# A change to a kernel

A Trainium2 kernel in raw Bass. Each change is traced through the code before it is run; then its result is given, and at the end why.

## The inputs

The reference program's inputs, by name, type and shape:

~~~text
L0_attn_x: float32 [16, 256, 128]
L0_attn_W_in: float32 [128, 256]
L0_attn_conv_x_w: float32 [4, 1, 128]
L0_attn_conv_x_b: float32 [128]
L0_attn_conv_z_w: float32 [4, 1, 128]
L0_attn_conv_z_b: float32 [128]
L0_attn_W_xdbl: float32 [128, 96]
L0_attn_W_dt: float32 [64, 128]
L0_attn_inv_dt: float32 [128]
L0_attn_D: float32 [128]
L0_attn_W_out: float32 [256, 128]
L0_attn_b_out: float32 [128]
L0_ffn_Wqkv: float32 [6, 128, 3072]
L0_ffn_q_scale: float32 [6, 64]
L0_ffn_k_scale: float32 [6, 64]
L0_ffn_Wo: float32 [6, 1024, 128]
L0_ffn_ln_g: float32 [6, 128]
L0_ffn_ln_b: float32 [6, 128]
L0_ffn_W1: float32 [6, 128, 682]
L0_ffn_b1: float32 [6, 682]
L0_ffn_W2: float32 [6, 341, 128]
L0_ffn_b2: float32 [6, 128]
~~~

## The kernel

This version passes the check below. Parts that the changes do not touch are left out, as marked.

~~~python
from contextlib import ExitStack
import numpy as np
import concourse.bass as bass
from concourse import mybir
ALU = mybir.AluOpType
ACT = mybir.ActivationFunctionType
AX_X = mybir.AxisListType.X
F32 = mybir.dt.float32
F32R = mybir.dt.float32r
P = 128
BATCH, SEQ, DIM = 16, 256, 128
TOKENS = BATCH * SEQ
GB = 2
GT = GB * SEQ
GROUPS = TOKENS // GT
TILES = TOKENS // P
DEPTH, HEADS, DH, WINDOW = 6, 16, 64, 32
INNER = HEADS * DH
PAIRS = HEADS // 2
FF = int(DIM * 4 * 2 / 3)
FCH = [(0, 128), (128, 128), (256, FF - 256)]
D_STATE, DT_RANK, D_CONV = 16, 64, 4
QK_SCALE = 8.0
MASKED = -1e30
R_LOG2 = 24
NBLK = 2 * PAIRS
STEPS = PAIRS * GB
UW = 2 * P + WINDOW
# ... lines 29 to 34 stand in the diff
NSQ = 8
KUP = float(2 ** (R_LOG2 // 2))
ITEMS = DEPTH * GROUPS
CHUNKS = 8
WC = 512
W1C = FF
ROLES = ("prev2", "prev", "cur", "next")
# ... lines 42 to 67 left out
BANK_USES = [use for step in BANK_STEPS for use in step]
BANK_OF = {use[1:3]: use[3] for use in BANK_USES}
def build(nc, x_in, W_in, W_xdbl, W_dt, W_out, mvec, Wqkv, Wo, W1, W2, lvec, tabs_c, mask_c, ident_c,
          headsum_c, statepick_c, out):
    ctx = ExitStack()
    with ctx:
        def sb(name, shape, dt=F32):
            return ctx.enter_context(nc.sbuf_tensor(name, shape, dt))
        def sem(name):
            return ctx.enter_context(nc.semaphore(name))
        xT = sb("xT", [P, TOKENS])
        rot = sb("rot", [P, 2 * PAIRS, GT])
        wide = sb("wide", [P, PAIRS, GT])
        sq = sb("sq", [P, NSQ, GT])
# ... lines 82 to 96 left out
        pr = sb("pr", [P, 4, 2, UW])
        pt = sb("pt", [P, 4, 2, 2, P + WINDOW])
        rkb = sb("rkb", [P, KSLOT, GT])
        rkb_r = rkb[:, :, :].bitcast(F32R)
        xn_h = sb("xn_h", [P, GT], F32R)
        xn_l = sb("xn_l", [P, GT], F32R)
        gg = sb("gg", [P, 3, GT])
# ... lines 104 to 107 left out
        ident = sb("ident", [P, P])
# ... lines 109 to 121 left out
        mv = sb("mv", [P, NMV])
        st = rsum[:, 0:4 * TILES].rearrange("p (a t) -> p a t", t=TILES)
        eps = sb("eps", [P, 1])
        bank = [ctx.enter_context(nc.psum_tensor(f"bank{i}", [P, GT], F32)) for i in range(8)]
        k_dram = nc.dram_tensor("k_scratch", (2, 2, 4, GT), F32, kind="Internal").ap()
        s_dram = nc.dram_tensor("s_scratch", (P, TOKENS), F32, kind="Internal").ap()
        rotw = rot[:, :, :].rearrange("p a n -> p (a n)")
        wide_f = wide[:, :, :].rearrange("p a n -> p (a n)")
        vt_f = vtok[:, :, :].rearrange("p a n -> p (a n)")
        mx = bank[1][:, UW:UW + 4].rearrange("p (t i) -> p t i", t=2)
        xtok = rotw[:, 0:TOKENS].rearrange("p (t c) -> p t c", c=DIM)
# ... lines 133 to 139 stand in the diff
        w_out = ab[:, 1, 1, 0:2 * P]
        PADW = SEQ + D_CONV - 1
# ... lines 142 to 154 stand in the diff
        ln0_mean = sem("ln0_mean")
        ln0_sq = sem("ln0_sq")
        ln0_var = sem("ln0_var")
        ln0_rstd = sem("ln0_rstd")
        ln0_xn = sem("ln0_xn")
        ln0_tr = sem("ln0_tr")
        ln0_xT = sem("ln0_xT")
        consts_made = sem("consts_made")
# ... lines 163 to 171 stand in the diff
        w_hi, w_lo = sem("w_hi"), sem("w_lo")
        lv_ok, lvq_ok = sem("lv_ok"), sem("lvq_ok")
        x_hi, x_split = sem("x_hi"), sem("x_split")
        swap_in = [sem(f"swap_in_{r}") for r in range(2)]
        qk_proj, qk_sq, qk_mul, qk_rot = sem("qk_proj"), sem("qk_sq"), sem("qk_mul"), sem("qk_rot")
        sq_part, sq_clamp, r_ln, r_exp = (sem(n) for n in ("sq_part", "sq_clamp", "r_ln", "r_exp"))
        k_kept = sem("k_kept")
        kb_in = [sem(f"kb_in_{r}") for r in range(KSLOT)]
        v_proj, v_sb = sem("v_proj"), sem("v_sb")
        rq_T, rq_sb = sem("rq_T"), sem("rq_sb")
        k_norm = sem("k_norm")
        sc_ps, sc_max, sc_bias, p_exp, p_rden, p_norm, p_T, p_Tsb, o_ps, o_sb = (
            sem(n) for n in ("sc_ps", "sc_max", "sc_bias", "p_exp", "p_rden", "p_norm", "p_T", "p_Tsb", "o_ps", "o_sb"))
        at_out, at_add = sem("at_out"), sem("at_add")
        xs_in = sem("xs_in")
        f_cen, f_xc, f_sq, f_var, f_ln, f_rstd, f_xn, f_gb, f_hi, f_split = (
            sem(f"f_{n}") for n in ("cen", "xc", "sq", "var", "ln", "rstd", "xn", "gb", "hi", "split"))
        f_g, f_gcp, f_gelu, f_a, f_h, f_dn, f_add = (sem(f"f_{n}") for n in ("g", "gcp", "gelu", "a", "h", "dn", "add"))
# ... lines 190 to 196 stand in the diff
                    g_mul, g_T, g_out]
        block = ctx.enter_context(nc.Block())
        def held(eng, n):
            if not isinstance(n, int):
                eng.to_reg(n)
            return n
        class Bases:
            def __init__(self, eng, it, credited, plain=()):
                if isinstance(it, int):
                    self.n = {m: it * m + CREDIT for m in credited}
                    self.z = {m: it * m for m in plain}
                else:
                    self.n = {m: eng.snap(it * m + CREDIT) for m in credited}
                    self.z = {m: eng.snap(it * m) for m in plain}
        def use_bank(kind, i):
            return bank[BANK_OF[kind, i]]
        def group_of(role, o):
            return o[ROLES.index(role)]
        def flow(eng, turn, credited, plain=()):
            def bases(it):
                return Bases(eng, it, credited, plain)
            def layer(l):
                with eng.Fori(0, 2) as h:
                    for k in range(2):
                        g = eng.snap(h * 2 + k)
                        it = eng.snap(h * 2 + (l * GROUPS + (2 + k)))
                        turn(bases(it), (-2, -1, 0, 1), k, (g, eng.snap(g + 1), eng.snap(g + 4)),
# ... lines 224 to 227 left out
            with eng.Fori(0, DEPTH - 1) as l:
                layer(l)
                for k, kind in enumerate(("load", "T0", "T1", "T2")):
                    turn(bases(eng.snap(l * GROUPS + (6 + k))), (-2, -1, 0, 1), k % 2,
                         ((4 + k) % GROUPS, (5 + k) % GROUPS, k % GROUPS), kind, l)
# ... lines 233 to 236 left out
            turn(bases(ITEMS), (-2, -1, None, None), 0, (6, 7, None), "", l)
            turn(bases(ITEMS + 1), (-2, None, None, None), 1, (7, None, None), "", l)
        def head_scale(t, p, b):
            m = p % 4 // 2
            return t[:, p // 4, 2 * b:2 * b + 2, p % 2, 2 * m:2 * m + 2]
        def three_pass(eng, o, wh, wl, ah, al):
# ... lines 243 to 248 stand in the diff
            return ap.rearrange("p (b t) -> p b t", b=GB)
        def qk_chunk(t, a):
            return t[:, :, :].rearrange("p (r a) c -> p r (a c)", r=2)[:, :, 2 * P * a:2 * P * a + 2 * P]
        def chunk_views(c):
            if c in (0, 2, 3, 4):
                a = max(c - 1, 0)
                return (raw[:, c % 2, :].rearrange("p (r n) -> p r n", r=2), qk_chunk(wqk_h, a), qk_chunk(wqk_l, a))
            if c in (1, 5):
                cols = slice(WC * (c // 5), WC * (c // 5) + WC)
                return raw[:, c % 2, :], wv_h[:, cols], wv_l[:, cols]
            cols = slice(FF * (c - 6), FF * (c - 6) + FF)
            return raw[:, c % 2, 0:FF], w1_h[:, cols], w1_l[:, cols]
        @block.sync
        def _(sp_e):
            sp_e.dma_start(xtok, x_in.rearrange("b (t p) c -> p (b t) c", p=P)).then_inc(xtok_in, 16)
            for dst, src in ((ident[:, :], ident_c), (w_in, W_in), (mv[:, :], mvec),
                             (w_xdbl, W_xdbl), (w_dt[0:DT_RANK, :], W_dt),
                             (w_out[:, :].rearrange("p (t c) -> p t c", t=2), W_out.rearrange("(t p) c -> p t c", p=P)),
                             (statepick[0:96, :, :], statepick_c), (lv_all[:, :], lvec),
# ... lines 268 to 276 stand in the diff
                    sp_e.wait_ge(w_lo, done)
                if c in (0, 2, 3, 4):
                    a = max(c - 1, 0)
                    for r in range(2):
                        cols = slice(INNER * r + 2 * P * a, INNER * r + 2 * P * a + 2 * P)
                        sp_e.dma_start(raw[:, c % 2, 2 * P * r:2 * P * r + 2 * P],
                                       Wqkv[bass.ds(layer, 1), :, cols].rearrange("l p n -> p (l n)"))\
                            .then_inc(raw_in[c % 2], 16)
                elif c in (1, 5):
                    c0 = 2 * INNER + WC * (c // 5)
                    sp_e.dma_start(raw[:, c % 2, :], Wqkv[bass.ds(layer, 1), :, c0:c0 + WC].rearrange("l p n -> p (l n)"))\
                        .then_inc(raw_in[c % 2], 16)
                else:
                    c0 = FF * (c - 6)
                    sp_e.dma_start(raw[:, c % 2, 0:FF], W1[bass.ds(layer, 1), :, c0:c0 + FF].rearrange("l p n -> p (l n)"))\
                        .then_inc(raw_in[c % 2], 16)
            def load_wo(layer):
                sp_e.dma_start(wo[:, :, :], Wo[bass.ds(layer, 1), :, :].rearrange("l (t p) c -> p (l t) c", p=P))\
# ... lines 295 to 300 left out
            def turn(n, o, par, gs, kind, l):
# ... lines 302 to 304 left out
                def swap(j, q):
                    made = held(sp_e, n16 + (16 * q + j + 1))
                    sp_e.wait_ge(qk_mul, made)
# ... lines 308 to 328 left out
                def shift(q):
# ... lines 330 to 332 left out
                    sp_e.dma_start(seqs(xs)[0:64], src[0:64]).then_inc(xs_in, 16)
                    sp_e.dma_start(seqs(xs)[64:128, :, 1:SEQ], src[64:128, :, 0:SEQ - 1]).then_inc(xs_in, 16)
# ... lines 335 to 360 left out
            sp_e.wait_ge(f_add, ITEMS + CREDIT)
# ... lines 362 to 364 left out
            with sp_e.Fori(0, GROUPS) as g:
                sp_e.wait_ge(g_out, g + 1 + CREDIT)
                sp_e.dma_start(ov[:, bass.ds(g * 4, 4), :], xtok[:, bass.ds(g * 4, 4), :]).then_inc(out_dma, 16)
            sp_e.wait_ge(out_dma, 16 * GROUPS)
        @block.tensor
        def _(pe):
            pe.wait_ge(consts_in, 16 * NCONST)
            pe.wait_ge(ln0_xn, 1)
            for t in range(TILES):
                if t >= 16 and t % 4 == 0:
                    pe.wait_ge(ln0_xT, t // 4 - 3)
                mm = pe.transpose(bank[t // 4 % 4][:, t % 4 * P:t % 4 * P + P], xtok[:, t, :], ident[:, :])
# ... lines 377 to 407 stand in the diff
                chunk0 = pe.snap((l + 1) * CHUNKS) if kind in ("T0", "T1", "T2") else None
                def free_bank(k):
                    reader = {"qk": (qk_sq, n16, 16), "rqT": (rq_sb, n2, 2), "wo": (at_add, n1, 1), "cen": (f_xc, n1, 1),
                              "var": (f_ln, n1, 1), "g": (f_gcp, n3, 3), "a": (f_h, n3, 3), "dn": (f_add, n1, 1)}
                    before = dict(zip(ROLES, (-3 if prev2 is not None else None, prev2, prev, cur)))
                    for b in range(k - 1, k - 1 - len(BANK_USES), -1):
                        role, what, i, bk = BANK_USES[b]
                        q = group_of(role, o) if b >= 0 else before[role]
                        if bk == BANK_USES[k][3] and q is not None:
                            read, base, per = reader[what]
                            pe.wait_ge(read, base + (q * per + i + 1))
                            return
                def q_norms(h, q, bk):
# ... lines 421 to 423 left out
                    for t in range(4):
                        mm = pe.transpose(bk[:, t * P:t * P + P], rsum[:, t * P:t * P + P], ident[:, :])
                    mm.then_inc(rq_T, 1)
                def project(j, q, bk):
                    if j == 0:
                        pe.wait_ge(x_split, n1 + (q + 1))
# ... lines 430 to 432 left out
                    three_pass(pe, bk[:, :], wqk_h[:, blk, :], wqk_l[:, blk, :],
                               xh[:, 1 - par, :, :].rearrange("p b t -> p (b t)"),
                               xl[:, 1 - par, :, :].rearrange("p b t -> p (b t)")).then_inc(qk_proj, 1)
# ... lines 436 to 452 left out
                def square_sums(k, q):
                    pe.wait_ge(qk_sq, n16 + (16 * q + 4 * k + 4))
                    if k % 2 == 0:
                        pe.wait_ge(sq_clamp, n2 + (2 * q + k // 2))
# ... lines 457 to 460 left out
                    mm.then_inc(sq_part, 1)
                def scores(s):
# ... lines 463 to 470 left out
                    for half, c, k0 in SCORE_TILES:
                        part = slice(64 * (half % 2), 64 * (half % 2) + 64)
# ... lines 473 to 502 left out
                def project_out(c, q):
                    if c == 0 and kind in ("start", "T2"):
                        pe.wait_ge(wo_in, 16 if kind == "start" else pe.snap(l * 16 + 32))
# ... lines 506 to 516 left out
                def up(half, c, q, bk):
# ... lines 518 to 523 left out
                    three_pass(pe, bk[0:cn, :], w1_h[:, cols], w1_l[:, cols], xn_h[:, :], xn_l[:, :]).then_inc((f_a, f_g)[half], 1)
                def down(c, q):
                    cn = FCH[c][1]
                    if c == 0 and kind == "first":
                        pe.wait_ge(w2_in, l * 32 + 32 if isinstance(l, int) else pe.snap(l * 32 + 32))
# ... lines 529 to 575 left out
            with pe.Fori(0, GROUPS) as g:
                pe.wait_ge(g_mul, g + 1 + CREDIT)
                pe.wait_ge(g_out, g + CREDIT)
                for t in range(4):
                    mm = pe.transpose(bank[0][:, t * P:t * P + P], ab[:, 1, 0, t * P:t * P + P], ident[:, :])
                mm.then_inc(g_T, 1)
        @block.scalar
        def _(act):
            act.wait_ge(ln0_mean, 1)
            act.activation(xsq, xtok, ACT.Square).then_inc(ln0_sq, 1)
            act.wait_ge(ln0_var, 1)
            act.activation(st[:, 2, :], st[:, 1, :], ACT.Ln).then_inc(link["act"], 1)
            act.wait_ge(link["act"], 1)
# ... lines 589 to 618 stand in the diff
                landed = held(act, total * layer + due if isinstance(layer, int) else act.snap(layer * total + due))
                settle(act)
                act.wait_ge(raw_in[c % 2], landed)
                src, hi, _ = chunk_views(c)
                act.activation(hi, src, ACT.Copy).then_inc(w_hi, 1)
            def turn(n, o, par, gs, kind, l):
                prev2, prev, cur, nxt = o
                n1, n2, n3, n4, n8, n16 = (n.n[k] for k in (1, 2, 3, 4, 8, 16))
                nl = act.snap(l + 1) if kind in ("T0", "T2") else None
                def square(j, q):
                    act.wait_ge(qk_mul, n16 + (16 * q + j + 1))
                    if j % 4 == 0 and (cur is not None or j >= 8):
                        act.wait_ge(sq_part, n4 + (4 * q + j // 4 - 1))
                    act.activation(sq[:, j % NSQ, :], use_bank("qk", j)[:, :], ACT.Square).then_inc(qk_sq, 1)
                def probabilities(s):
# ... lines 634 to 638 left out
                    for i in range(2):
                        for t in range(2):
                            cs = slice(0, P) if t == 0 else slice(P, UW)
                            ins = act.activation(pr[:, s % 4, i, cs], sm[:, s % 2, i, cs], ACT.Exp,
                                                 bias=nb[:, s, t, i:i + 1], scale=head_scale(rq, p, b)[:, t, i:i + 1],
                                                 accum_out=den[:, s, t, i:i + 1])
                    ins.then_inc(p_exp, 1)
                def copy_outputs(p, q):
# ... lines 647 to 649 left out
                    act.activation(wide[:, p, :], bank[3][:, :], ACT.Copy).then_inc(o_sb, 1)
                def copy_v(i, q):
                    c, b = i // 2, i % 2
                    act.wait_ge(v_proj, n8 + (8 * q + i + 1))
                    act.activation(vtok[:, 2 * b:2 * b + 2, c * VW:c * VW + VW],
                                   bank[3][:, :].rearrange("p (t c) -> p t c", t=2), ACT.Copy).then_inc(v_sb, 1)
                def norms(h, q, ln):
                    if q is not None:
                        act.wait_ge(sq_clamp, n2 + (2 * q + h + 1))
                        act.activation(rsum[:, :], rsum[:, :], ACT.Ln, scale=float(2 ** R_LOG2)).then_inc(r_ln, 1)
                    if ln is not None:
                        act.wait_ge(f_var, n1 + (ln + 1))
                        act.activation(xs, use_bank("var", 0)[:, :], ACT.Ln, bias=eps[:, 0:1]).then_inc(f_ln, 1)
                    if q is not None:
                        act.wait_ge(r_ln, n2 + (2 * q + h + 1))
                        act.activation(rsum[:, :], rsum[:, :], ACT.Exp, scale=-0.5).then_inc(r_exp, 1)
                    if ln is not None:
                        act.wait_ge(f_ln, n1 + (ln + 1))
                        act.activation(xs, xs, ACT.Exp, scale=-0.5).then_inc(f_rstd, 1)
                def gate(c, q):
                    cn = FCH[c][1]
                    act.wait_ge(f_g, n3 + (3 * q + c + 1))
                    act.activation(gg[0:cn, c, :], use_bank("g", c)[0:cn, :], ACT.Identity,
                                   bias=lv[0:cn, V_B1G + c:V_B1G + c + 1]).then_inc(f_gcp, 1)
                def gelu(q):
                    for c in range(3):
                        cn = FCH[c][1]
                        act.wait_ge(f_gcp, n3 + (3 * q + c + 1))
                        act.activation(gg[0:cn, c, :], gg[0:cn, c, :], ACT.Gelu).then_inc(f_gelu, 1)
# ... lines 679 to 684 left out
                for s in range(16):
# ... lines 686 to 695 left out
                    if s == 7 and prev is not None:
                        act.wait_ge(f_cen, n1 + (prev + 1))
                        act.activation(xs, use_bank("cen", 0)[:, :], ACT.Square).then_inc(f_sq, 1)
                        act.activation(xn, use_bank("cen", 0)[:, :], ACT.Copy).then_inc(f_xc, 1)
# ... lines 700 to 710 left out
                        split_high(nl, 7)
                    if nxt is not None:
                        square(s, nxt)
                    if s == 10 and prev is not None:
                        act.wait_ge(f_gb, n1 + (prev + 1))
                        act.activation(xn_h[:, :], xn, ACT.Copy).then_inc(f_hi, 1)
# ... lines 717 to 723 stand in the diff
                act.wait_ge(f_add, DEPTH * GROUPS + CREDIT)
                act.wait_ge(g_mul, g + CREDIT)
                act.activation(ab[:, 0, 0, :], xT[:, bass.ds(g * GT, GT)], ACT.Silu).then_inc(g_silu, 1)
        @block.gpsimd
# ... lines 728 to 739 stand in the diff
                z128, z256 = n.z[128], n.z[256]
                def normalise(e, q):
                    count = held(pool, n16 + (16 * q + e + 1))
                    settle(pool)
                    pool.wait_ge(p_rden, count)
                    for i in range(2):
                        for t in range(2):
                            cs = slice(0, P) if t == 0 else slice(P, UW)
                            ins = pool.tensor_scalar(pr[:, e % 4, i, cs], pr[:, e % 4, i, cs],
                                                     rden[:, e, t, i:i + 1], 1.0, ALU.mult, ALU.mult)
                    ins.then_inc(p_norm, 1)
                def rotate(j, q):
                    pool.wait_ge(swap_in[j % 2], z256 + (256 * q + 32 * (j // 2) + 32))
                    pool.wait_ge(qk_mul, n16 + (16 * q + j + 1))
                    pool.tensor_tensor(rot[:, PAIRS * (j % 2) + j // 2, :], ab[:, j % 2, 0, :], swp[:, j % 2, :],
                                       ALU.add).then_inc(qk_rot, 1)
                def scale_k(p, q):
                    pool.wait_ge(kb_in[p % KSLOT], z128 + (128 * q + 32 * (p // KSLOT) + 32))
                    pool.wait_ge(qk_rot, n16 + (16 * q + 2 * p + 2))
                    pool.tensor_tensor(rot[:, PAIRS + p, :], rot[:, PAIRS + p, :], rkb[:, p % KSLOT, :], ALU.mult)\
                        .then_inc(k_norm, 1)
                def normed(q):
# ... lines 762 to 768 left out
                    pool.tensor_tensor(xn, xn, xs, ALU.mult).then_inc(f_xn, 1)
# ... lines 770 to 773 left out
                def low(q):
                    pool.wait_ge(f_hi, n1 + (q + 1))
                    pool.tensor_tensor(xn_l[:, :], xn, xn_h[:, :].bitcast(F32), ALU.subtract).then_inc(f_split, 1)
# ... lines 777 to 796 left out
        def _(dve):
            chain = [0]
            def linked(ins):
                chain[0] += 1
                ins.then_inc(link["dve"], 1)
# ... lines 802 to 805 left out
            for pad in (pad_x, pad_z):
                dve.memset(pad[:, :, 0:1], 0.0)
                dve.memset(pad[:, :, 1 + SEQ:PADW], 0.0)
            dve.wait_ge(xtok_in, 16)
            linked(dve.tensor_reduce(st[:, 0, :], xtok, AX_X, ALU.add))
            linked(dve.tensor_scalar(st[:, 1, :], st[:, 0, :], 1.0 / DIM, None, ALU.mult))
            dve.tensor_tensor(xtok, xtok, st[:, 1, :].unsqueeze(2).to_broadcast([P, TILES, DIM]), ALU.subtract)\
                .then_inc(ln0_mean, 1)
            dve.wait_ge(ln0_sq, 1)
            linked(dve.tensor_reduce(st[:, 0, :], xsq, AX_X, ALU.add))
            dve.tensor_scalar(st[:, 1, :], st[:, 0, :], 1.0 / DIM, 1e-5, ALU.mult, ALU.add).then_inc(ln0_var, 1)
            dve.wait_ge(ln0_rstd, 1)
            dve.tensor_tensor(xtok, xtok, st[:, 3, :].unsqueeze(2).to_broadcast([P, TILES, DIM]), ALU.mult)\
                .then_inc(ln0_xn, 1)
            for q in range(GROUPS):
                dve.wait_ge(ln0_tr, q + 1)
                dve.tensor_copy(xT[:, q * GT:q * GT + GT], bank[q % 4][:, :]).then_inc(ln0_xT, 1)
            dve.wait_ge(consts_in, 16 * NCONST)
            dve.tensor_scalar(center_w[:, :], ident[:, :], 1.0 / DIM, None, ALU.subtract)
            dve.tensor_copy(pick_B[0:96, :, :], statepick[0:96, 0:D_STATE, :])
            dve.tensor_copy(pick_C[0:96, :, :], statepick[0:96, D_STATE:2 * D_STATE, :])
# ... lines 827 to 885 stand in the diff
                dve.wait_ge(w_hi, made)
                src, hi, lo = chunk_views(c)
                dve.tensor_tensor(lo, src, hi.bitcast(F32), ALU.subtract).then_inc(w_lo, 1)
            def layer_tables(layer):
                base = layer * 2 if isinstance(layer, int) else dve.snap(layer * 2)
                dve.tensor_copy(lvq[:, :], lv_all[:, bass.ds(layer * NVEC + V_QS, 2)]).then_inc(lvq_ok, 1)
                dve.wait_ge(lvq_ok, base + 1)
                for i, (c, up) in enumerate(((0, 1.0), (0, 1.0), (1, KUP), (1, KUP))):
                    ins = dve.tensor_scalar(ltab[:, i, :], tab[:, i, :], lvq[:, c:c + 1], up, ALU.mult, ALU.mult)
                ins.then_inc(lvq_ok, 1)
                dve.wait_ge(lvq_ok, base + 2)
            def layer_vectors(layer):
                dve.tensor_copy(lv[:, :], lv_all[:, bass.ds(layer * NVEC, NVEC)]).then_inc(lv_ok, 1)
                dve.wait_ge(lv_ok, layer + 1)
            def split_high_x(g, buf):
                src = seqs(xT[:, bass.ds(g * GT, GT)])
                dve.tensor_copy(xh[0:64, buf, :, :], src[0:64])
                dve.tensor_copy(xh[64:128, buf, :, 1:SEQ], src[64:128, :, 0:SEQ - 1]).then_inc(x_hi, 1)
            def split_low_x(g, buf, count, half):
                src = seqs(xT[:, bass.ds(g * GT, GT)])
                if half == 0:
                    dve.wait_ge(x_hi, count)
                    dve.tensor_tensor(xl[0:64, buf, :, :], src[0:64], xh[0:64, buf, :, :].bitcast(F32), ALU.subtract)
                else:
                    dve.tensor_tensor(xl[64:128, buf, :, 1:SEQ], src[64:128, :, 0:SEQ - 1],
                                      xh[64:128, buf, :, 1:SEQ].bitcast(F32), ALU.subtract).then_inc(x_split, 1)
            def turn(n, o, par, gs, kind, l):
# ... lines 913 to 916 left out
                def products(j, q):
                    dve.wait_ge(qk_proj, n16 + (16 * q + j + 1))
                    if cur is not None or j >= 2:
                        dve.wait_ge(qk_rot, n16 + (16 * q + j - 1))
                    for i in range(2):
                        ins = dve.tensor_tensor(seqs(ab[:, j % 2, i, :]), seqs(use_bank("qk", j)[:, :]),
                                                ltab[:, 2 * (j % 2) + i:2 * (j % 2) + i + 1, :]
                                                .to_broadcast([P, GB, SEQ]), ALU.mult)
                    ins.then_inc(qk_mul, 1)
                def scale_q(h, q):
# ... lines 927 to 930 left out
                    dve.tensor_scalar(nrq[:, h, :, :, :], src, -up, None, ALU.mult).then_inc(rq_sb, 1)
                def residual(q):
                    dve.wait_ge(at_out, n4 + (4 * q + 4))
                    dst = xT[:, bass.ds(gs[1] * GT, GT)]
                    dve.tensor_tensor(dst, dst, use_bank("wo", 0)[:, :], ALU.add).then_inc(at_add, 1)
# ... lines 936 to 943 left out
                def copy_probs(e, q):
# ... lines 945 to 948 left out
                    dve.tensor_copy(pt[:, e % 4, :, :, 0:P],
                                    bank[2][:, :].rearrange("p (i t c) -> p i t c", i=2, t=2)).then_inc(p_Tsb, 1)
                def maxima(s):
# ... lines 952 to 957 left out
                    for i in range(2):
                        for t in range(2):
                            cs = slice(0, P) if t == 0 else slice(P, UW)
                            ins = dve.tensor_tensor_reduce(sm[:, s % 2, i, cs], bank[i][:, cs], mask[:, cs],
                                                           1.0, -3e38, ALU.add, ALU.max, mx[:, t, i:i + 1])
                    ins.then_inc(sc_max, 1)
# ... lines 964 to 966 left out
                    dve.tensor_tensor(nb[:, s, :, :], mx, head_scale(nrq, p, b), ALU.mult).then_inc(sc_bias, 1)
                def clamp(h, q):
                    dve.wait_ge(sq_part, n4 + (4 * q + 2 * h + 2))
# ... lines 970 to 972 left out
                    dve.tensor_scalar(rsum[:, :], bank[7][:, :], 1e-24, None, ALU.max).then_inc(sq_clamp, 1)
                def gated(c, q):
# ... lines 975 to 977 left out
                    dve.scalar_tensor_tensor(gg[0:cn, c, :], use_bank("a", c)[0:cn, :], lv[0:cn, V_B1A + c:V_B1A + c + 1],
                                             gg[0:cn, c, :], ALU.add, ALU.mult).then_inc(f_h, 1)
# ... lines 980 to 1043 left out
            with dve.Fori(0, GROUPS) as g:
                dve.wait_ge(g_silu, g + 1)
                dve.wait_ge(g_T, g + CREDIT)
                dve.tensor_tensor(ab[:, 1, 0, :], ab[:, 0, 0, :], rotw[:, bass.ds(TOKENS + g * GT, GT)], ALU.mult)\
                    .then_inc(g_mul, 1)
                dve.wait_ge(g_T, g + 1 + CREDIT)
                dst = rotw[:, bass.ds(g * GT, GT)]
                dve.tensor_tensor(dst, dst, bank[0][:, :], ALU.add).then_inc(g_out, 1)
def constants():
# ... lines 1053 to 1058 left out
    scale = (base[None, :] ** power[:, None]).astype(np.float32)
# ... lines 1060 to 1068 left out
    wide = np.arange(P + WINDOW)[None, :] - WINDOW
# ... lines 1070 to 1114 left out
~~~

## The check

Each version is built for the chip and then run in the instruction-level simulator with its race detector on. The run must end, and the outputs must be finite and agree with the reference within bounds. A version can fail by a data race, a semaphore race, a deadlock, NaN or inf, wrong values, a read of memory that it has not written, or a refusal by the build. The simulator fills memory that was never written with NaN and refuses most reads of bytes that still belong to an earlier tile.

## Change 1, to the kernel above

~~~diff
--- before.py
+++ after.py
@@ -29,6 +29,7 @@
 V_QS, V_KS, V_G, V_B, V_B2, V_B1A, V_B1G, NVEC = 0, 1, 2, 3, 4, 5, 8, 11
 M_CXW, M_CZW, M_CXB, M_CZB, M_DT2, M_D, M_BO, NMV = 0, 4, 8, 9, 10, 11, 12, 13
 CREDIT = 1
+NH = 4
 VW = INNER // 4
 QUADS = PAIRS // 2
 KSLOT = 2
@@ -133,7 +134,8 @@
         xsq = rotw[:, TOKENS:2 * TOKENS].rearrange("p (t c) -> p t c", c=DIM)
         statepick = vt_f[:, 0:32 * P].rearrange("p (n c) -> p n c", c=P)
         pick_B, pick_C = wqk_h, wqk_l
-        xd_h, xd_l = rkb_r[0:96, 0, :], rkb_r[0:96, 1, :]
+        xd_h = (rkb_r[0:96, 0, :], xn_h[0:96, :])
+        xd_l = (rkb_r[0:96, 1, :], xn_l[0:96, :])
         w_in = ab[:, 0, 0, 0:2 * P]
         w_xdbl = ab[:, 0, 1, 0:DT_RANK + 2 * D_STATE]
         w_dt = ab[:, 1, 0, 0:P]
@@ -142,13 +144,16 @@
         pad_x = sm[:, 0, :, 0:PADW]
         pad_z = sm[:, 1, :, 0:PADW]
         ct = [rot[:, i, :] for i in range(4)]
-        u, z_act, xd, delta, du, acc, yy, dtmp = (rot[:, 4 + i, :] for i in range(8))
-        dA = [rot[:, 12 + i, :] for i in range(2)]
-        dBu = [rot[:, 14 + i, :] for i in range(2)]
-        hst = [wide[:, i, :] for i in range(2)]
-        hC = [wide[:, 2 + i, :] for i in range(2)]
-        sp = [wide[:, 4 + i, :] for i in range(2)]
-        s_out = wide[:, 6, :]
+        u, z_act, delta, du = ([rot[:, i, :], rot[:, i + 1, :]] for i in (4, 6, 9, 11))
+        xd, yy = rot[:, 8, :], rot[:, 13, :]
+        sp = [rot[:, 14 + i, :] for i in range(2)]
+        hst = [wide[:, i, :] for i in range(NH)]
+        hC = [wide[:, NH + i, :] for i in range(4)]
+        s_out = gg[:, 2, :]
+        dA = [sq[:, i, :] for i in range(4)]
+        dBu = [sq[:, 4 + i, :] for i in range(4)]
+        B_sb = [pr[:, i, :, 0:SEQ] for i in range(2)]
+        C_sb = [gg[:, i, :] for i in range(2)]
         consts_in = sem("consts_in")
         xtok_in = sem("xtok_in")
         link = {e: sem(f"{e}_link") for e in ("dve", "act")}
@@ -163,9 +168,9 @@
         m_proj, m_pad, m_conv, m_silu, m_xdbl, m_xd = (sem(f"m_{n}") for n in ("proj", "pad", "conv", "silu", "xdbl", "xd"))
         m_dt, m_soft, m_soft2, m_softl, m_delta, m_B, m_C = (
             sem(f"m_{n}") for n in ("dt", "soft", "soft2", "softl", "delta", "B", "C"))
-        m_dA, m_dBu, m_scan, m_hC, m_acc, m_y, m_s, m_sout, m_sdma = (
-            sem(f"m_{n}") for n in ("dA", "dBu", "scan", "hC", "acc", "y", "s", "sout", "sdma"))
-        m_x, m_cv, m_rl, m_du = (sem(f"m_{n}") for n in ("x", "cv", "rl", "du"))
+        m_Bs, m_Cs, m_dA, m_dBu, m_scan, m_hC, m_acc, m_y, m_s, m_sout, m_sdma = (
+            sem(f"m_{n}") for n in ("Bs", "Cs", "dA", "dBu", "scan", "hC", "acc", "y", "s", "sout", "sdma"))
+        m_cv, m_rl, m_du = (sem(f"m_{n}") for n in ("cv", "rl", "du"))
         m_xh, m_xsplit = sem("m_xh"), sem("m_xsplit")
         raw_in = [sem(f"raw_in_{r}") for r in range(2)]
         wo_in, w2_in = sem("wo_in"), sem("w2_in")
@@ -190,7 +195,7 @@
         s_in = sem("s_in")
         g_silu, g_mul, g_T, g_out, out_dma = (sem(n) for n in ("g_silu", "g_mul", "g_T", "g_out", "out_dma"))
         NCONST = 11
-        credited = [m_sout, m_conv, m_s, m_sdma, x_hi, x_split, qk_proj, qk_sq, qk_mul, qk_rot, sq_part, sq_clamp,
+        credited = [x_hi, x_split, qk_proj, qk_sq, qk_mul, qk_rot, sq_part, sq_clamp,
                     r_ln, r_exp, v_proj, v_sb, rq_T, rq_sb, k_norm, sc_ps, sc_max, sc_bias,
                     p_exp, p_rden, p_norm, p_T, p_Tsb, o_ps, o_sb, at_out, at_add, f_cen, f_xc, f_sq, f_var,
                     f_ln, f_rstd, f_xn, f_gb, f_hi, f_split, f_g, f_gcp, f_gelu, f_a, f_h, f_dn, f_add,
@@ -243,6 +248,17 @@
             eng.matmul(o, wh, ah, start=True, stop=False)
             eng.matmul(o, wl, ah, start=False, stop=False)
             return eng.matmul(o, wh, al, start=False, stop=True)
+        def after(eng, what, g, per, k):
+            if not isinstance(g, int):
+                eng.wait_ge(what, eng.snap(g * per + k))
+            elif g * per + k > 0:
+                eng.wait_ge(what, g * per + k)
+        def state_groups(eng, group):
+            group(0, 0, True)
+            with eng.Fori(0, (GROUPS - 2) // 2) as h:
+                group(eng.snap(h * 2 + 1), 1, True)
+                group(eng.snap(h * 2 + 2), 0, True)
+            group(GROUPS - 1, 1, False)
         def settle(eng):
             eng.wait_ge(consts_made, 1)
         def seqs(ap):
@@ -268,9 +284,9 @@
                              (tab[:, :, :], tabs_c), (mask[:, :], mask_c), (headsum[:, :, :], headsum_c)):
                 sp_e.dma_start(dst, src).then_inc(consts_in, 16)
             with sp_e.Fori(0, GROUPS) as g:
-                sp_e.wait_ge(m_sout, g + 1 + CREDIT)
+                sp_e.wait_ge(m_sout, g + 1)
                 sp_e.dma_start(s_dram[:, bass.ds(g * GT, GT)], s_out).then_inc(m_sdma, 16)
-            sp_e.wait_ge(m_sdma, 16 * GROUPS + CREDIT)
+            sp_e.wait_ge(m_sdma, 16 * GROUPS)
             def load_chunk(layer, c):
                 done = sp_e.snap(layer * CHUNKS + (c - 1)) if not isinstance(layer, int) else layer * CHUNKS + c - 1
                 if not isinstance(layer, int) or done > 0:
@@ -377,31 +393,59 @@
                 if t % 4 == 3:
                     mm.then_inc(ln0_tr, 1)
             pe.wait_ge(ln0_xT, GROUPS)
-            with pe.Fori(0, GROUPS) as g:
-                pe.wait_ge(m_x, g + 1)
-                pe.wait_ge(m_sout, g + CREDIT)
-                pe.matmul(bank[0][:, :], w_in[:, 0:P], dtmp, start=True, stop=True).then_inc(m_proj, 1)
-                pe.matmul(bank[1][:, :], w_in[:, P:2 * P], dtmp, start=True, stop=True).then_inc(m_proj, 1)
-                pe.wait_ge(m_silu, g * 2 + 1)
-                pe.matmul(bank[2][0:96, :], w_xdbl, u, start=True, stop=True).then_inc(m_xdbl, 1)
-                pe.wait_ge(m_xd, g + 1)
-                pe.matmul(bank[3][:, :], w_dt[0:DT_RANK, :], xd[0:DT_RANK, :], start=True, stop=True).then_inc(m_dt, 1)
-                pe.wait_ge(m_xsplit, g + 1)
+            def prelude(part, g, par):
+                if part == "proj":
+                    for i in range(2):
+                        after(pe, m_pad, g, 2, i - 1)
+                        pe.matmul(bank[i][:, :], w_in[:, i * P:i * P + P], xT[:, bass.ds(g * GT, GT)], start=True,
+                                  stop=True).then_inc(m_proj, 1)
+                if part == "xdbl":
+                    after(pe, m_silu, g, 2, 1)
+                    after(pe, m_xsplit, g, 1, 0)
+                    pe.matmul(bank[2][0:96, :], w_xdbl, u[par], start=True, stop=True).then_inc(m_xdbl, 1)
+                if part == "dt":
+                    after(pe, m_xd, g, 1, 1)
+                    after(pe, m_soft, g, 1, 0)
+                    after(pe, m_rl, g, 1, 0)
+                    pe.matmul(bank[3][:, :], w_dt[0:DT_RANK, :], xd[0:DT_RANK, :], start=True, stop=True)\
+                        .then_inc(m_dt, 1)
+            def add_state(n, g):
+                after(pe, m_hC, g, D_STATE, n + 1)
+                if n == 0:
+                    after(pe, m_y, g, 1, 0)
+                pe.matmul(bank[7][:, :], ident[:, :], hC[n % 4], start=(n == 0), stop=(n == D_STATE - 1)).then_inc(m_acc, 1)
+            def state_out(g, par):
+                after(pe, m_y, g, 1, 1)
+                after(pe, m_sout, g, 1, 0)
+                pe.matmul(bank[6][:, :], w_out[:, 0:P], yy, start=True, stop=False)
+                pe.matmul(bank[6][:, :], w_out[:, P:2 * P], z_act[par], start=False, stop=True).then_inc(m_s, 1)
+            def group(g, par, more):
+                before = g - 1 if isinstance(g, int) else pe.snap(g - 1)
+                following = g + 1 if isinstance(g, int) else pe.snap(g + 1)
+                after(pe, m_xsplit, g, 1, 1)
                 for n in range(D_STATE):
-                    if n >= 2:
-                        pe.wait_ge(m_dBu, g * D_STATE + n - 1)
-                    pe.matmul(bank[4 + n % 2][:, :], pick_B[0:96, n, :], xd_h, start=True, stop=False)
-                    pe.matmul(bank[4 + n % 2][:, :], pick_B[0:96, n, :], xd_l, start=False, stop=True).then_inc(m_B, 1)
-                    if n >= 2:
-                        pe.wait_ge(m_hC, g * D_STATE + n - 1)
-                    pe.matmul(bank[6 + n % 2][:, :], pick_C[0:96, n, :], xd_h, start=True, stop=False)
-                    pe.matmul(bank[6 + n % 2][:, :], pick_C[0:96, n, :], xd_l, start=False, stop=True).then_inc(m_C, 1)
-                pe.wait_ge(m_y, g + 1)
-                pe.wait_ge(m_silu, g * 2 + 2)
-                pe.matmul(bank[2][:, :], w_out[:, 0:P], yy, start=True, stop=False)
-                pe.matmul(bank[2][:, :], w_out[:, P:2 * P], z_act, start=False, stop=True).then_inc(m_s, 1)
+                    after(pe, m_Bs, g, D_STATE, n)
+                    pe.matmul(bank[4][:, :], pick_B[0:96, n, :], xd_h[par], start=True, stop=False)
+                    pe.matmul(bank[4][:, :], pick_B[0:96, n, :], xd_l[par], start=False, stop=True).then_inc(m_B, 1)
+                    after(pe, m_Cs, g, D_STATE, n)
+                    pe.matmul(bank[5][:, :], pick_C[0:96, n, :], xd_h[par], start=True, stop=False)
+                    pe.matmul(bank[5][:, :], pick_C[0:96, n, :], xd_l[par], start=False, stop=True).then_inc(m_C, 1)
+                    if n >= 3:
+                        add_state(n - 3, g)
+                    elif not isinstance(g, int) or g > 0:
+                        add_state(n + 13, before)
+                    if n == 4 and (not isinstance(g, int) or g > 0):
+                        state_out(before, 1 - par)
+                    if more and n in (1, 8, 11):
+                        prelude({1: "proj", 8: "xdbl", 11: "dt"}[n], following, 1 - par)
+            for part in ("proj", "xdbl", "dt"):
+                prelude(part, 0, 0)
+            state_groups(pe, group)
+            for n in (13, 14, 15):
+                add_state(n, GROUPS - 1)
+            state_out(GROUPS - 1, 1)
             pe.wait_ge(consts_made, 1)
-            pe.wait_ge(m_sout, GROUPS + CREDIT)
+            pe.wait_ge(m_sout, GROUPS)
             def turn(n, o, par, gs, kind, l):
                 prev2, prev, cur, nxt = o
                 n1, n2, n3, n4, n8, n16 = (n.n[k] for k in (1, 2, 3, 4, 8, 16))
@@ -589,30 +633,58 @@
             act.activation(st[:, 3, :], st[:, 2, :], ACT.Exp, scale=-0.5).then_inc(ln0_rstd, 1)
             act.wait_ge(consts_in, 16 * NCONST)
             act.wait_ge(consts_made, 1)
-            with act.Fori(0, GROUPS) as g:
-                for i, pad in enumerate((pad_x, pad_z)):
-                    act.wait_ge(m_proj, g * 2 + (i + 1))
-                    act.wait_ge(m_conv, g * 2 + CREDIT)
-                    act.activation(pad[:, :, 1:1 + SEQ], seqs(bank[i][:, :]), ACT.Copy).then_inc(m_pad, 1)
-                for i, o in enumerate((u, z_act)):
-                    act.wait_ge(m_conv, g * 2 + (i + 1) + CREDIT)
-                    act.wait_ge(m_s, g + CREDIT)
-                    act.activation(o, ct[i], ACT.Silu).then_inc(m_silu, 1)
-                act.preload_act_table_set("natural_log_exp_and_others")
-                act.wait_ge(m_dt, g + 1)
-                act.activation(sp[0], bank[3][:, :], ACT.Abs, bias=mv[:, M_DT2:M_DT2 + 1]).then_inc(m_soft, 1)
-                act.wait_ge(m_soft, g + 1)
-                act.activation(sp[1], sp[0], ACT.Exp, scale=-1.0).then_inc(m_soft2, 1)
-                act.wait_ge(m_soft2, g + 1)
-                act.activation(sp[0], sp[1], ACT.Ln, bias=1.0).then_inc(m_softl, 1)
-                act.wait_ge(m_delta, g + 1)
+            def prelude(part, g, par):
+                if part == "pads":
+                    for i, pad in enumerate((pad_x, pad_z)):
+                        after(act, m_proj, g, 2, i + 1)
+                        after(act, m_conv, g, 2, i - 1)
+                        act.activation(pad[:, :, 1:1 + SEQ], seqs(bank[i][:, :]), ACT.Copy).then_inc(m_pad, 1)
+                if part == "silu":
+                    after(act, m_y, g, 1, -1)
+                    after(act, m_s, g, 1, -1)
+                    for i, o in enumerate((u[par], z_act[par])):
+                        after(act, m_conv, g, 2, i + 1)
+                        act.activation(o, ct[i], ACT.Silu).then_inc(m_silu, 1)
+                    act.preload_act_table_set("natural_log_exp_and_others")
+                if part == "xd":
+                    after(act, m_xdbl, g, 1, 1)
+                    after(act, m_dt, g, 1, 0)
+                    act.activation(xd[0:96, :], bank[2][0:96, :], ACT.Copy).then_inc(m_xd, 1)
+                    act.activation(xd_h[par], bank[2][0:96, :], ACT.Copy).then_inc(m_xh, 1)
+                if part == "soft":
+                    after(act, m_dt, g, 1, 1)
+                    after(act, m_delta, g, 1, 0)
+                    act.activation(sp[0], bank[3][:, :], ACT.Abs, bias=mv[:, M_DT2:M_DT2 + 1]).then_inc(m_soft, 1)
+                    after(act, m_soft, g, 1, 1)
+                    act.activation(sp[1], sp[0], ACT.Exp, scale=-1.0).then_inc(m_soft2, 1)
+                    after(act, m_soft2, g, 1, 1)
+                    act.activation(sp[0], sp[1], ACT.Ln, bias=1.0).then_inc(m_softl, 1)
+            def state_out(g):
+                after(act, m_s, g, 1, 1)
+                after(act, m_sdma, g, 16, 0)
+                act.activation(s_out, bank[6][:, :], ACT.Identity, bias=mv[:, M_BO:M_BO + 1]).then_inc(m_sout, 1)
+            def group(g, par, more):
+                before = g - 1 if isinstance(g, int) else act.snap(g - 1)
+                following = g + 1 if isinstance(g, int) else act.snap(g + 1)
+                after(act, m_delta, g, 1, 1)
                 for n in range(D_STATE):
-                    if n >= 2:
-                        act.wait_ge(m_scan, g * D_STATE + (n - 1))
-                    act.activation(dA[n % 2], delta, ACT.Exp, scale=-float(n + 1)).then_inc(m_dA, 1)
-                act.wait_ge(m_s, g + 1 + CREDIT)
-                act.wait_ge(m_sdma, g * 16 + CREDIT)
-                act.activation(s_out, bank[2][:, :], ACT.Identity, bias=mv[:, M_BO:M_BO + 1]).then_inc(m_sout, 1)
+                    after(act, m_B, g, D_STATE, n + 1)
+                    after(act, m_dBu, g, D_STATE, n - 1)
+                    act.activation(B_sb[n % 2], seqs(bank[4][:, :]), ACT.Copy).then_inc(m_Bs, 1)
+                    after(act, m_scan, g, D_STATE, n - 3)
+                    act.activation(seqs(dA[n % 4])[:, :, 1:SEQ], seqs(delta[par])[:, :, 1:SEQ], ACT.Exp,
+                                   scale=-float(n + 1)).then_inc(m_dA, 1)
+                    after(act, m_C, g, D_STATE, n + 1)
+                    after(act, m_hC, g, D_STATE, n - 1)
+                    act.activation(C_sb[n % 2], bank[5][:, :], ACT.Copy).then_inc(m_Cs, 1)
+                    if n == 5 and (not isinstance(g, int) or g > 0):
+                        state_out(before)
+                    if more and n in (2, 7, 9, 12):
+                        prelude({2: "pads", 7: "silu", 9: "xd", 12: "soft"}[n], following, 1 - par)
+            for part in ("pads", "silu", "xd", "soft"):
+                prelude(part, 0, 0)
+            state_groups(act, group)
+            state_out(GROUPS - 1)
             def split_high(layer, c):
                 total = 112 if c % 2 == 0 else 80
                 due = {0: 32, 2: 64, 4: 96, 6: 112, 1: 16, 3: 48, 5: 64, 7: 80}[c]
@@ -717,7 +789,7 @@
             act.preload_act_table_set("natural_log_exp_and_others")
             for c in range(CHUNKS):
                 if c == 0:
-                    act.wait_ge(m_sout, GROUPS + CREDIT)
+                    act.wait_ge(m_sout, GROUPS)
                 split_high(0, c)
             flow(act, turn, (1, 2, 3, 4, 8, 16))
             with act.Fori(0, GROUPS) as g:
@@ -728,12 +800,24 @@
         def _(pool):
             for i, c in enumerate(credited):
                 pool.memset(credit[:, i:i + 1], 0.0).then_inc(c, CREDIT)
-            with pool.Fori(0, GROUPS) as g:
-                for n in range(1, D_STATE):
-                    pool.wait_ge(m_hC, g * D_STATE + (n + 1))
-                    if n > 1:
-                        pool.wait_ge(m_acc, g * (D_STATE - 1) + (n - 1))
-                    pool.tensor_tensor(acc, hC[0] if n == 1 else acc, hC[n % 2], ALU.add).then_inc(m_acc, 1)
+            def weigh(n, g, par):
+                after(pool, m_scan, g, D_STATE, n + 1)
+                after(pool, m_Cs, g, D_STATE, n + 1)
+                after(pool, m_acc, g, D_STATE, n - 3)
+                pool.tensor_tensor(hC[n % 4], hst[n % NH], C_sb[n % 2], ALU.mult).then_inc(m_hC, 1)
+            def group(g, par, more):
+                before = g - 1 if isinstance(g, int) else pool.snap(g - 1)
+                after(pool, m_du, g, 1, 1)
+                for n in range(D_STATE):
+                    after(pool, m_Bs, g, D_STATE, n + 1)
+                    after(pool, m_scan, g, D_STATE, n - 3)
+                    pool.tensor_tensor(seqs(dBu[n % 4]), seqs(du[par]), B_sb[n % 2], ALU.mult).then_inc(m_dBu, 1)
+                    if n >= 1:
+                        weigh(n - 1, g, par)
+                    elif not isinstance(g, int) or g > 0:
+                        weigh(D_STATE - 1, before, 1 - par)
+            state_groups(pool, group)
+            weigh(D_STATE - 1, GROUPS - 1, 1)
             def turn(n, o, par, gs, kind, l):
                 prev2, prev, cur, nxt = o
                 n1, n2, n8, n16 = (n.n[k] for k in (1, 2, 8, 16))
@@ -827,59 +911,64 @@
             dve.tensor_scalar(mv[:, M_DT2:M_DT2 + 1], mv[:, M_DT2:M_DT2 + 1], 2.0, None, ALU.mult).then_inc(consts_made, 1)
             dve.wait_ge(consts_made, 1)
             dve.wait_ge(ln0_xT, GROUPS)
-            with dve.Fori(0, GROUPS) as g:
-                g16 = dve.snap(g * D_STATE)
-                dve.wait_ge(m_s, g + CREDIT)
-                dve.tensor_copy(dtmp, xT[:, bass.ds(g * GT, GT)]).then_inc(m_x, 1)
-                for i, (pad, w0, b0) in enumerate(((pad_x, M_CXW, M_CXB), (pad_z, M_CZW, M_CZB))):
-                    dve.wait_ge(m_pad, g * 2 + (i + 1))
-                    dve.tensor_scalar(seqs(ct[2 + i]), pad[:, :, 0:SEQ], mv[:, w0:w0 + 1], mv[:, b0:b0 + 1],
-                                      ALU.mult, ALU.add).then_inc(m_cv, 1)
-                    for k in range(1, D_CONV):
+            for i in range(4):
+                dve.memset(seqs(dA[i])[:, :, 0:1], 0.0)
+            def prelude(part, g, par):
+                if part[:4] == "conv":
+                    i, k0 = int(part[4]), int(part[5])
+                    pad, w0, b0 = ((pad_x, M_CXW, M_CXB), (pad_z, M_CZW, M_CZB))[i]
+                    if k0 == 0:
+                        after(dve, m_pad, g, 2, i + 1)
+                        dve.tensor_scalar(seqs(ct[2 + i]), pad[:, :, 0:SEQ], mv[:, w0:w0 + 1], mv[:, b0:b0 + 1],
+                                          ALU.mult, ALU.add).then_inc(m_cv, 1)
+                        after(dve, m_silu, g, 2, i - 1)
+                    for k in (1,) if k0 == 0 else (2, 3):
                         src, dst = (ct[2 + i], ct[i]) if k % 2 else (ct[i], ct[2 + i])
-                        dve.wait_ge(m_cv, g * 6 + (i * 3 + k))
+                        after(dve, m_cv, g, 6, i * 3 + k)
                         ins = dve.scalar_tensor_tensor(seqs(dst), pad[:, :, k:k + SEQ], mv[:, w0 + k:w0 + k + 1],
                                                        seqs(src), ALU.mult, ALU.add)
                         ins.then_inc(m_cv if k < D_CONV - 1 else m_conv, 1)
-                dve.wait_ge(m_xdbl, g + 1)
-                dve.tensor_copy(xd[0:96, :], bank[2][0:96, :]).then_inc(m_xd, 1)
-                dve.wait_ge(m_xd, g + 1)
-                dve.tensor_copy(xd_h, xd[0:96, :]).then_inc(m_xh, 1)
-                dve.wait_ge(m_xh, g + 1)
-                dve.tensor_tensor(xd_l, xd[0:96, :], xd_h.bitcast(F32), ALU.subtract).then_inc(m_xsplit, 1)
-                dve.wait_ge(m_dt, g + 1)
-                dve.wait_ge(m_soft, g + 1)
-                dve.tensor_scalar(delta, bank[3][:, :], mv[:, M_DT2:M_DT2 + 1], 0.0, ALU.add, ALU.max).then_inc(m_rl, 1)
-                dve.wait_ge(m_softl, g + 1)
-                dve.wait_ge(m_rl, g + 1)
-                dve.tensor_tensor(delta, delta, sp[0], ALU.add).then_inc(m_delta, 1)
-                dve.wait_ge(m_delta, g + 1)
-                dve.tensor_tensor(du, delta, u, ALU.mult).then_inc(m_du, 1)
-                dve.wait_ge(m_du, g + 1)
-                def emit(n):
-                    dve.wait_ge(m_C, g16 + (n + 1))
-                    dve.wait_ge(m_scan, g16 + (n + 1))
-                    if n >= 2:
-                        dve.wait_ge(m_acc, g * (D_STATE - 1) + max(1, n - 2))
-                    dve.tensor_tensor(hC[n % 2], hst[n % 2], bank[6 + n % 2][:, :], ALU.mult).then_inc(m_hC, 1)
+                if part == "xlow":
+                    after(dve, m_xh, g, 1, 1)
+                    dve.tensor_tensor(xd_l[par], bank[2][0:96, :], xd_h[par].bitcast(F32), ALU.subtract)\
+                        .then_inc(m_xsplit, 1)
+                if part == "relu":
+                    after(dve, m_dt, g, 1, 1)
+                    after(dve, m_soft, g, 1, 1)
+                    dve.tensor_scalar(delta[par], bank[3][:, :], mv[:, M_DT2:M_DT2 + 1], 0.0, ALU.add, ALU.max)\
+                        .then_inc(m_rl, 1)
+                if part == "delta":
+                    after(dve, m_softl, g, 1, 1)
+                    after(dve, m_rl, g, 1, 1)
+                    dve.tensor_tensor(delta[par], delta[par], sp[0], ALU.add).then_inc(m_delta, 1)
+                    after(dve, m_delta, g, 1, 1)
+                    dve.tensor_tensor(du[par], delta[par], u[par], ALU.mult).then_inc(m_du, 1)
+            def skip(g, par):
+                after(dve, m_acc, g, D_STATE, D_STATE)
+                after(dve, m_s, g, 1, 0)
+                dve.scalar_tensor_tensor(yy, u[par], mv[:, M_D:M_D + 1], bank[7][:, :], ALU.mult, ALU.add).then_inc(m_y, 1)
+            PARTS = {3: ("conv00",), 4: ("conv02",), 5: ("conv10",), 6: ("conv12",), 10: ("xlow",), 12: ("relu",),
+                     14: ("delta",)}
+            def group(g, par, more):
+                before = g - 1 if isinstance(g, int) else dve.snap(g - 1)
+                following = g + 1 if isinstance(g, int) else dve.snap(g + 1)
                 for n in range(D_STATE):
-                    dve.wait_ge(m_B, g16 + (n + 1))
-                    if n >= 2:
-                        dve.wait_ge(m_hC, g16 + (n - 1))
-                    dve.tensor_tensor(dBu[n % 2], du, bank[4 + n % 2][:, :], ALU.mult).then_inc(m_dBu, 1)
-                    if n >= 1:
-                        emit(n - 1)
-                    dve.wait_ge(m_dBu, g16 + (n + 1))
-                    dve.wait_ge(m_dA, g16 + (n + 1))
-                    for b in range(GB):
-                        cs = slice(b * SEQ, b * SEQ + SEQ)
-                        ins = dve.tensor_tensor_scan(hst[n % 2][:, cs], dA[n % 2][:, cs], dBu[n % 2][:, cs], 0.0,
-                                                     ALU.mult, ALU.add)
-                    ins.then_inc(m_scan, 1)
-                emit(D_STATE - 1)
-                dve.wait_ge(m_acc, (g + 1) * (D_STATE - 1))
-                dve.scalar_tensor_tensor(yy, u, mv[:, M_D:M_D + 1], acc, ALU.mult, ALU.add).then_inc(m_y, 1)
-            dve.wait_ge(m_sout, GROUPS + CREDIT)
+                    after(dve, m_dA, g, D_STATE, n + 1)
+                    after(dve, m_dBu, g, D_STATE, n + 1)
+                    after(dve, m_hC, g, D_STATE, n - 3)
+                    dve.tensor_tensor_scan(hst[n % NH], dA[n % 4], dBu[n % 4], 0.0,
+                                           ALU.mult, ALU.add).then_inc(m_scan, 1)
+                    if n == 2 and (not isinstance(g, int) or g > 0):
+                        skip(before, 1 - par)
+                    if more:
+                        for part in PARTS.get(n, ()):
+                            prelude(part, following, 1 - par)
+            for n in sorted(PARTS):
+                for part in PARTS[n]:
+                    prelude(part, 0, 0)
+            state_groups(dve, group)
+            skip(GROUPS - 1, 1)
+            dve.wait_ge(m_sout, GROUPS)
             def split_low(layer, c):
                 made = held(dve, layer * CHUNKS + c + 1 if isinstance(layer, int) else dve.snap(layer * CHUNKS + (c + 1)))
                 settle(dve)
~~~

### Trace

1. The hunks in order.
- NH = 4 is added.
- xd_h and xd_l become pairs: rkb_r slots plus xn_h and xn_l.
- State buffers move. u, z_act, delta and du are doubled in rot 4..7 and 9..12, xd is rot 8, yy rot 13, sp rot 14..15. hst is wide 0..3, hC wide 4..7, dA sq 0..3, dBu sq 4..7, B_sb pr 0..1, C_sb gg 0..1, s_out gg 2.
- m_Bs and m_Cs are added, m_x goes, and m_sout, m_conv, m_s, m_sdma leave `credited`.
- `after` and `state_groups` are new.
- Sync drops CREDIT.
- PE is pipelined: banks 0, 1 projection, 2 xdbl, 3 dt, 4 B, 5 C, 6 output, 7 accumulator.
- ACT copies B and C to SBUF; Pool makes dBu and hC; DVE scans once over 512 columns.
- Final waits lose CREDIT.

2. Group walk. TOKENS is 4096, GT 512, GROUPS 8. `group(0, 0, True)`, then h = 0, 1, 2 gives 1..6, then `group(GROUPS - 1, 1, False)` is 7. Parity is g % 2 throughout, so `1 - par` is right for both neighbours. Preludes run for 0 outside and for 1..7 as `following`; each runs once.

3. Bank 4 and B_sb. PE waits m_Bs >= 16g+n before B(n), so copy n-1 has read bank 4. ACT waits m_B >= 16g+n+1, then m_dBu >= 16g+n-1, so dBu(n-2) has left B_sb[n % 2]. At g=1, n=0 the last wait is 15, which is dBu(14) of group 0, slot 0. Bank 5 and C_sb follow the same pattern with m_Cs and m_hC >= 16g+n-1. Both close.

4. The rings of four. dA(n) waits m_scan >= 16g+n-3, that is scan n-4, the last reader of its slot. Pool's dBu uses the same count. `weigh(n)` waits m_acc >= 16g+n-3, so add_state(n-4) has read hC[n % 4]. The scan waits m_hC >= 16g+n-3, so weigh(n-4) has read hst[n % NH]. For g=0, n=3 every count is 0 and skipped; at n=4 it is 1. Since 16 is a multiple of 4, slots continue over groups.

5. Does one scan over 512 columns leak sequence 0 into sequence 1? `dve.memset(seqs(dA[i])[:, :, 0:1], 0.0)` zeroes columns 0 and 256, and ACT writes only `[:, :, 1:SEQ]`. At column 256 the state becomes 0*h + dBu, a reset. No state-phase writer touches those columns again. The Trainium skill says a same-engine read after write on VectorE needs more than the queue. Here the memsets precede the prelude's waits on m_cv, incremented by later DVE instructions, and intervening DVE work, before the first scan. Closed.

6. Is everything read also written? B_sb is `pr[:, i, :, 0:SEQ]`, shape [128, 2, 256], written whole from seqs(bank[4]) and read by Pool with that same view. Pool reads du, B_sb, hst and C_sb, all SBUF; PSUM is read only by ACT and DVE. xd_h[1] is xn_h[0:96], F32R, written by ACT before PE; xd_l follows through m_xh and m_xsplit. The dt product reads xd[0:64], inside the written 96 rows.

7. Group seam, g=1. PE at n=0, 1, 2 adds states 13, 14, 15 of group 0. State 15 needs m_hC >= 16, from Pool's `weigh(D_STATE - 1, before, 1 - par)` after dBu(0). That needs m_Bs >= 17, from ACT n=0, which waits m_B >= 17 and m_dBu >= 15. No cycle. DVE does scans 0..2, then skip(0), waiting m_acc >= 16; PE reaches it at n=2. Scan 2 needs m_dBu >= 19, hence Bs 19 and B(2), issued before PE's add of state 15. PE at n=3 starts bank 7 afresh after m_y >= 1. Does the start matmul destroy the sum? No, skip has read it. The Trainium skill says first_mm clears only its own bank, so interleaved groups in banks 4 to 6 do not disturb bank 7.

8. Output. PE n=4 runs state_out(0) after m_y >= 1; ACT n=5 waits m_s >= 1 and m_sdma >= 0; DMA g waits m_sout >= g+1. For before=1, m_sdma >= 16 means DMA 0 has left gg slot 2. One DMA at a time uses m_sdma, so a count of 16 is complete. PE waits m_sout >= before ahead of reusing bank 6.

9. Prelude for f = g+1. Projection of bank i waits m_pad >= 2f+i-1, the copy of bank i in f-1. The pad copy waits m_conv >= 2f+i-1. conv00 waits m_silu >= 2f-1 before ct[0], conv10 waits 2f before ct[1]. m_cv takes three per half, and the waits 6f+3i+k for k=1..3 match. For f=0, -1 and 0 are skipped.

10. Are u and z_act overwritten early? Silu waits m_y and m_s >= f-1. For f=2 that is 1: skip(0) and state_out(0) finished, the last readers of parity 0. In group 1, PE n=4 and DVE n=2 supply them before ACT n=7. Closed.

11. Banks 2 and 3. xdbl waits m_xsplit >= f; DVE reads bank 2 only after m_xh, so ACT's two reads are over. dt waits m_soft and m_rl >= f; DVE's relu waits m_soft >= f+1, so ACT and DVE do not meet in bank 3. ACT n=12 waits m_delta >= f before writing sp[0]. delta and du of parity f were last read in f-2, behind m_soft and the m_dBu waits of the scans. Closed.

12. Order of parts across engines: PE proj 1, ACT pads 2, DVE conv 3..6, ACT silu 7, PE xdbl 8, ACT xd 9, DVE xlow 10, PE dt 11, ACT soft 12, DVE relu 12, delta 14. Each part needs only earlier steps; DVE's relu follows scan 12, whose dA ACT issues before its soft part. No cycle found. Startup runs in the same order.

13. Zero waits. With register g=1, before=0 gives `after(pe, m_sout, g, 1, 0)`, m_sdma and m_s waits of 0. They pass at once, and rightly, since nothing has used bank 6, s_out or yy. The passing code steers clear of zero with CREDIT and `max(1, n - 2)`; the Trainium skill does not say that zero is illegal. This stays a residual risk, as does the number of snapped registers.

14. Handover. Group 7 has no prelude. Afterwards PE adds 13, 14, 15 and runs state_out(7, 1); Pool weighs state 15, DVE skips 7, ACT outputs 7, so m_sout reaches 8. PE, ACT and DVE wait 8, and Sync waits m_sdma 128 before load_chunk, so raw_in orders later gg writes behind the last DMA. pick_B in wqk_h is overwritten only after m_sout 8. rot 0..7 held xtok, whose transposes precede ln0_xT 8, and xsq was read by DVE earlier. No tile is added, so space does not grow.

15. Every reused slot has a matching count, and no cycle appears. The riskiest new access is bank 7, restarted by add_state(0) while skip of the previous group must read it; `after(pe, m_y, g, 1, 0)` closes it. The forecast is a pass, with the zero-valued register waits as the main doubt.

Verdict before the run: it passes the check (chance of passing: 77 in 100).

### Result

The version passed the check.

## Why change 1 passed

A near version failed with a data race:

~~~text
PsumBankConflict: PSUM bank conflict (core 0): Activation READ(bank3) and the earlier DVE READ(bank3) both use PSUM bank 3, partitions 0-31, and nothing orders them: the earlier instruction is DVE instruction #38 and engine Activation is only synchronized with DVE instructions through #36.
[cut]
~~~

From that version to this one (the hunks that bear on the fault; 7 others are left out):

~~~diff
--- before.py
+++ after.py
@@ -935,4 +935,5 @@
                 if part == "relu":
                     after(dve, m_dt, g, 1, 1)
+                    after(dve, m_soft, g, 1, 1)
                     dve.tensor_scalar(delta[par], bank[3][:, :], mv[:, M_DT2:M_DT2 + 1], 0.0, ALU.add, ALU.max)\
                         .then_inc(m_rl, 1)
~~~

The easiest place to break is bank 3. After the dt product, two engines read it: ACT with `act.activation(sp[0], bank[3][:, :], ACT.Abs, ...)` and DVE with the `relu` part writing `delta[par]`. Both wait for m_dt at g+1, which orders each behind PE but not against the other. In the passing version DVE also has `after(dve, m_soft, g, 1, 1)`. ACT's Abs increments m_soft, so its read has completed before DVE's starts.

The near version lacks that line, and its message names an Activation READ and a DVE READ of bank 3 with nothing between them. The only printed reads of bank 3 by those engines in the state phase are this pair. The rule comes from the message and from the Trainium skill's PSUM page: two engines in one bank and quadrant collide, reads against reads included.

The reverse side holds too. PE's next dt waits for m_soft and m_rl at f, and ACT's next Abs waits for that product. Bank 2 has the same two readers, kept apart because `xlow` waits for m_xh, incremented by ACT's second read. Seven other hunks also separate the versions and are not printed; the message names only the two reads of bank 3, which the added wait orders.

On a chip. No chip run of this version is shown, and a pass in the simulator leaves that open.

The trace in hindsight. The forecast was right. Step 11 decided it: "DVE's relu waits m_soft >= f+1, so ACT and DVE do not meet in bank 3" names exactly the wait missing from the near version. Step 15 ranked the restart of bank 7 as the riskiest access, while the near run broke at bank 3; the bank 7 order by m_y holds as traced. The doubt of step 13 is settled for the build and simulator: the register waits that come to 0 at before=0 were accepted, and the snapped registers fitted. Step 14's claim that raw_in orders later gg writes rests partly on left-out lines.

To carry over. When work on PSUM is split or moved between ScalarE and VectorE, list every pair of reads of one bank by the two engines and find a semaphore from one to the other; a shared wait on the producing matmul does not order them.
